# A change to a kernel

A Trainium2 kernel in raw Bass. Each change is traced through the code before it is run; then its result is given, and at the end why.

## The inputs

From the reference program:

~~~python
kernel_name = 'mk_decoder_postln_d1_seqx_r8_f6d164'
~~~

The reference program's inputs, by name, type and shape:

~~~text
x: float32 [64, 64, 128]
ctx_1024: float32 [64, 64, 128]
L0_attn_Wqkv: float32 [128, 384]
L0_attn_Wout: float32 [128, 128]
L0_xattn_Wq: float32 [128, 1024]
L0_xattn_bq: float32 [1024]
L0_xattn_Wk: float32 [128, 1024]
L0_xattn_bk: float32 [1024]
L0_xattn_Wv: float32 [128, 1024]
L0_xattn_bv: float32 [1024]
L0_xattn_Wu: float32 [1024, 128]
L0_xattn_bu: float32 [128]
L0_ffn_Wg: float32 [128, 8]
L0_ffn_Ws1: float32 [128, 256]
L0_ffn_Ws3: float32 [128, 256]
L0_ffn_Ws2: float32 [256, 128]
L0_ffn_We1: float32 [8, 128, 256]
L0_ffn_We3: float32 [8, 128, 256]
L0_ffn_We2: float32 [8, 256, 128]
~~~

## The kernel

This version passes the check below. Parts that the changes do not touch are left out, as marked.

~~~python
import math
from contextlib import ExitStack
import numpy as np
import concourse.bass as bass
from concourse import mybir
F32 = mybir.dt.float32
F32R = mybir.dt.float32r
I32 = mybir.dt.int32
ALU = mybir.AluOpType
ACT = mybir.ActivationFunctionType
AX = mybir.AxisListType
ds = bass.ds
P = 128
B, T, D = 64, 64, 128
PAIRS = B // 2
H = 16
HD = D // H
HK = 64
E, FF = 8, 256
EPS = 1e-5
FIRST_PAIRS = 4
MASKED = -1e30
SA_SCALE = 1.0 / math.sqrt(HD)
CA_SCALE = 1.0 / math.sqrt(HK)
SLOPES = [float(np.float32(2.0 ** (-8.0 * (h + 1) / H))) for h in range(H)]
def heads(ap):
# ... lines 27 to 33 stand in the diff
        def _(sp):
            load_first(sp)
        @block.vector
        def _(dve):
# ... lines 38 to 49 stand in the diff
                nc.vector.memset(t[:, :], value).then_inc(set_v, 1)
            dve.wait_ge(set_g, 5)
            nc.vector.tensor_reduce(head_mask[:, :], mask16[:, :].rearrange("p (g h) -> p h g", g=4),
                                    AX.X, ALU.add).then_inc(set_v, 1)
        @block.gpsimd
        def _(pool):
            for b in range(2):
                if b:
                    pool.wait_ge(set_g, 1)
                nc.gpsimd.iota(rel_i[64 * b:64 * b + 64, :], pattern=[[1, T]], base=0,
                               channel_multiplier=-1).then_inc(set_g, 1)
            pool.wait_ge(set_v, 3)
            pool.wait_ge(set_g, 2)
            nc.gpsimd.affine_select(out=ident[:, :], in_=ident[:, :], compare_op=ALU.not_equal, fill=1.0,
                                    base=0, pattern=[[-1, P]], channel_multiplier=1).then_inc(set_g, 1)
            nc.gpsimd.affine_select(out=mask16[:, :], in_=mask16[:, :], compare_op=ALU.is_ge, fill=0.0,
                                    base=0, pattern=[[-HD, H]], channel_multiplier=1).then_inc(set_g, 1)
# ... lines 67 to 73 stand in the diff
    km = sb("sa_km", [P, 2, 4, T])
    logit = sb("sa_logit", [P, H * T])
    under = sb("sa_under", [P, H * T])
# ... lines 77 to 93 stand in the diff
        return not isinstance(i, int) or i > back
    def pipeline(eng, body):
        for i in range(5):
            body(i)
        with eng.Fori(5, PAIRS - 1) as i:
            body(i)
        for i in range(PAIRS - 1, PAIRS + 4):
            body(i)
    with nc.Block() as block:
        @block.sync
        def _(sp):
            load_rest(sp)
        @block.tensor
        def _(pe):
            pe.wait_ge(w_in, 32)
            def body(i):
                if has(i, 0):
                    pe.wait_ge(s["xs"], i + 1)
# ... lines 112 to 117 stand in the diff
                    if later(i, 1):
                        pe.wait_ge(s["logit"], i * 2 - 2)
                    for g in range(4):
                        for b in range(2):
                            ins = nc.tensor.matmul(ps_s[g // 2][64 * b:64 * b + 64, 256 * (g % 2):256 * (g % 2) + 256],
                                                   qm[:, g, 64 * b:64 * b + 64],
                                                   km[:, b, :, :].rearrange("p h k -> p (h k)"), start=True, stop=True)
# ... lines 125 to 131 stand in the diff
                                        ident[:, :]).then_inc(s["ot_ps"], 1)
                if has(i, 0):
                    pe.wait_ge(s["xt"], i + 1)
                    if later(i, 0):
                        pe.wait_ge(s["qm"], i)
                        pe.wait_ge(s["km"], i)
                    for n in range(2):
                        nc.tensor.matmul(ps_qkv[:, P * n:P * n + P], wqkv[:, D * n:D * n + D], xt[:, :, 0, :],
                                         start=True, stop=True)
                    for b in range(2):
                        ins = nc.tensor.matmul(ps_x[:, P * (2 + b):P * (3 + b)],
# ... lines 143 to 160 stand in the diff
                    nc.tensor.matmul(ps_o[:, P:2 * P], ot[:, :], wout[:, :], start=True, stop=True).then_inc(s["y_ps"], 1)
                if has(i, 2):
                    for half in range(2):
                        pe.wait_ge(s["prob"], i * 2 - 3 + half)
                        if later(i, 2):
                            pe.wait_ge(s["pt"], i * 2 - 5 + half)
                        for j in range(4):
                            ins = nc.tensor.transpose(ps_p[half][:, P * j:P * j + P],
                                                      prob[:, P * (4 * half + j):P * (4 * half + j + 1)], ident[:, :])
                        ins.then_inc(s["pt_ps"], 1)
            pipeline(pe, body)
        @block.vector
        def _(dve):
            def copy_x(i):
                nc.vector.tensor_scalar(xs[:, :].unsqueeze(1), act[:, ds(i, 1), :], 1.0, None,
                                        ALU.mult).then_inc(s["xs"], 1)
            dve.wait_ge(x_in, 16)
            copy_x(0)
            def body(i):
                if has(i, 0) and has(i, -1):
                    dve.wait_ge(s["xt_ps"], i + 1)
# ... lines 182 to 187 stand in the diff
                    for half in range(2):
                        dve.wait_ge(s["score"], i * 2 - 1 + half)
                        if half == 0 and later(i, 1):
                            dve.wait_ge(s["shift"], i - 1)
                        nc.vector.tensor_tensor(heads(logit[:, 512 * half:512 * half + 512]),
                                                heads(ps_s[half][:, :]), table[:, 8 * half:8 * half + 8, :],
                                                ALU.add).then_inc(s["logit"], 1)
                if has(i, 0):
                    dve.wait_ge(s["qkv"], i + 1)
                    if later(i, 0):
                        dve.wait_ge(s["score"], i * 2)
                    nc.vector.tensor_tensor(km[:, :, :, :],
                                            ps_qkv[:, P:2 * P].rearrange("p (b k) -> p b k", b=2).unsqueeze(2)
                                            .broadcast_to((P, 2, 4, T)),
                                            head_mask[:, :].unsqueeze(1).unsqueeze(3).broadcast_to((P, 2, 4, T)),
                                            ALU.mult).then_inc(s["km"], 1)
                    nc.vector.tensor_tensor(qm[:, :, :], ps_qkv[:, 0:P].unsqueeze(1).broadcast_to((P, 4, P)),
                                            over_keys(quad_scale[:, :], P), ALU.mult).then_inc(s["qm"], 1)
# ... lines 206 to 226 stand in the diff
                                            ps_o[:, P:2 * P].unsqueeze(1), ALU.add).then_inc(s["y"], 1)
                    dve.wait_ge(s["y"], i - 3)
                    nc.vector.bn_stats(stats[:, ds(i - 4, 1), :], act[:, ds(i - 4, 1), :]).then_inc(s["st"], 1)
            pipeline(dve, body)
        @block.gpsimd
        def _(pool):
            def shift(i):
                pool.wait_ge(s["top"], i + 1)
                if later(i, 0):
                    pool.wait_ge(s["prob"], i * 2)
                nc.gpsimd.tensor_tensor(heads(under[:, :]), heads(logit[:, :]), over_keys(top[:, :]),
                                        ALU.subtract).then_inc(s["shift"], 1)
            for b in range(2):
                if b:
                    pool.wait_ge(s["causal"], 1)
                part = table[64 * b:64 * b + 64, :, :]
                nc.gpsimd.affine_select(out=part, in_=part, compare_op=ALU.is_ge, fill=MASKED,
# ... lines 244 to 258 stand in the diff
            def body(i):
                if has(i, 3):
                    for half in range(2):
                        actv.wait_ge(s["pt_ps"], i * 2 - 5 + half)
                        if half == 0 and later(i, 3):
                            actv.wait_ge(s["av"], i - 3)
                        nc.scalar.activation(pt[:, 4 * half:4 * half + 4, :].rearrange("p j q -> p (j q)"),
                                             ps_p[half][:, :], ACT.Copy).then_inc(s["pt"], 1)
                if has(i, 0):
                    actv.wait_ge(s["xt_ps"], i + 1)
                    if later(i, 0):
                        actv.wait_ge(s["qkv"], i)
                    nc.scalar.activation(xt[:, :, :, :],
                                         ps_x[:, 0:P].rearrange("p (b t) -> p b t", b=2).unsqueeze(2)
                                         .broadcast_to((P, 2, 2, T)), ACT.Copy).then_inc(s["xt"], 1)
                if has(i, 2):
                    actv.wait_ge(s["shift"], i - 1)
                    if later(i, 2):
                        actv.wait_ge(s["pt_ps"], i * 2 - 4)
                    for half in range(2):
                        part = slice(512 * half, 512 * half + 512)
                        nc.scalar.activation(prob[:, part], under[:, part], ACT.Exp).then_inc(s["prob"], 1)
                if has(i, 4):
                    actv.wait_ge(s["ot_ps"], i - 3)
                    if later(i, 4):
                        actv.wait_ge(s["y_ps"], i - 4)
# ... lines 285 to 298 stand in the diff
    tr = [sb(f"ab_tr{n}", [P, H // 2, P]) for n in range(3)]
    corr = sb("ab_corr", [P, H // 2])
    bk2 = sb("ab_bk2", [P, H // 2, 2])
    ln, ln_rstd = sem("ln1_var"), sem("ln1_rstd")
    even, odd = stats[:, :, 1], stats[:, :, 4]
    tr_ps, tr_act, tr_dve, corr_d, wq_ok = (sem("ab_" + n) for n in ("tr_ps", "tr_act", "tr_dve", "corr", "wq"))
    prod_ps, prod_hi, prod_lo, vec_ps, vec_ok = (sem("ab_" + n) for n in ("prod_ps", "hi", "lo", "vec_ps", "vec"))
    TURN = (0, 2, 1)
    fills = [(n, h2, 4 * half) for n in (1, 0) for half in range(2) for h2 in range(2)]
    def dest(pair, h2, j0):
        return pair[:, :, :].rearrange("c (j h) e -> c j h e", h=2)[:, j0:j0 + 4, h2, :]
    with nc.Block() as block:
        @block.sync
        def _(sp):
            first_context(sp)
        @block.gpsimd
        def _(pool):
            zero_cpad()
            pool.wait_ge(ln, 7)
            nc.gpsimd.tensor_tensor(rstd[:, :], var[:, :], power[:, :], ALU.pow).then_inc(ln_rstd, 1)
        @block.tensor
        def _(pe):
            for f in range(6):
                if f % 2 == 0:
                    pe.wait_ge(w_in[TURN[f // 2]], 16)
                if f >= 4:
                    pe.wait_ge((tr_act, tr_dve)[f % 2], (f - 4) // 2 + 1)
                for j in range(4):
                    c = P * (4 * (f % 2) + j)
                    ins = nc.tensor.transpose(ps[f % 4][:, P * j:P * j + P], raw[TURN[f // 2]][:, c:c + P],
                                              ident[:, :])
                ins.then_inc(tr_ps, 1)
            pe.wait_ge(w_in[3], 16)
            pe.wait_ge(tr_act, 2)
            pe.wait_ge(tr_dve, 2)
            for k, (n, h2, j0) in enumerate(fills):
                if k == 4:
                    pe.wait_ge(b_in, 80)
                    for j in range(8):
                        nc.tensor.matmul(ps[3][:, 0:1], wu[:, j, :], bv[:, j:j + 1], start=(j == 0), stop=(j == 7))
# ... lines 339 to 343 left out
                r = slice(64 * h2, 64 * h2 + 64)
                left, right = ((tr[1], tr[0]), (tr[2], wu))[n]
                for j in range(4):
                    ins = nc.tensor.matmul(ps[4 + k % 4][:, P * j:P * j + P], left[r, j0 + j, :], right[r, j0 + j, :],
# ... lines 348 to 350 left out
            for j in range(8):
                ins = nc.tensor.matmul(ps[0][:, 2 * j:2 * j + 2], tr[0][:, j, :], bk2[:, j, :], start=True, stop=True)
            ins.then_inc(vec_ps, 1)
        @block.scalar
        def _(actv):
            actv.preload_act_table(ACT.Exp)
            for n in range(3):
                actv.wait_ge(tr_ps, 2 * n + 1)
                nc.scalar.activation(tr[TURN[n]][:, 0:4, :].rearrange("p j e -> p (j e)"), ps[2 * n % 4][:, :],
                                     ACT.Copy).then_inc(tr_act, 1)
            for k, (n, h2, j0) in enumerate(fills):
                actv.wait_ge(prod_ps, k + 1)
                nc.scalar.activation(dest((a_hi, n_hi)[n], h2, j0), ps[4 + k % 4][:, :].rearrange("c (j e) -> c j e", j=4),
                                     ACT.Copy).then_inc(prod_hi, 1)
        @block.vector
        def _(dve):
            nc.vector.tensor_tensor(mean[:, :], even, odd, ALU.add).then_inc(ln, 1)
            nc.vector.tensor_tensor(rstd[:, :], even, odd, ALU.subtract).then_inc(ln, 1)
            nc.vector.tensor_tensor(var[:, :], stats[:, :, 2], stats[:, :, 5], ALU.add).then_inc(ln, 1)
            dve.wait_ge(ln, 3)
            nc.vector.tensor_scalar(mean[:, :], mean[:, :], 0.5, None, ALU.mult).then_inc(ln, 1)
            nc.vector.tensor_tensor(rstd[:, :], rstd[:, :], rstd[:, :], ALU.mult).then_inc(ln, 1)
            nc.vector.tensor_scalar(var[:, :], var[:, :], 1.0 / D, EPS, ALU.mult, ALU.add).then_inc(ln, 1)
            dve.wait_ge(ln, 6)
            nc.vector.scalar_tensor_tensor(out=var[:, :], in0=rstd[:, :], scalar=0.25, in1=var[:, :],
                                           op0=ALU.mult, op1=ALU.add).then_inc(ln, 1)
            def transposed(n):
                dve.wait_ge(tr_ps, 2 * n + 2)
                nc.vector.tensor_copy(tr[TURN[n]][:, 4:8, :].rearrange("p j e -> p (j e)"),
                                      ps[(2 * n + 1) % 4][:, :]).then_inc(tr_dve, 1)
# ... lines 381 to 385 left out
            for h2 in range(2):
                r = slice(64 * h2, 64 * h2 + 64)
                nc.vector.tensor_copy(bk2[r, :, h2], bk[r, :]).then_inc(vec_ok, 1)
# ... lines 389 to 396 left out
            nc.vector.tensor_scalar(corr[:, :], corr[:, :], CA_SCALE / D, None, ALU.mult).then_inc(corr_d, 1)
            dve.wait_ge(corr_d, 3)
            nc.vector.scalar_tensor_tensor(out=tr[0][:, :, :], in0=tr[0][:, :, :], scalar=CA_SCALE,
                                           in1=over_keys(corr[:, :], D), op0=ALU.mult, op1=ALU.add).then_inc(wq_ok, 1)
            for k, (n, h2, j0) in enumerate(fills):
                dve.wait_ge(prod_hi, k + 1)
                hi = dest((a_hi, n_hi)[n], h2, j0)
                nc.vector.tensor_tensor(dest((a_lo, n_lo)[n], h2, j0), ps[4 + k % 4][:, :].rearrange("c (j e) -> c j e", j=4),
                                        hi.bitcast(F32), ALU.subtract).then_inc(prod_lo, 1)
            dve.wait_ge(vec_ps, 1)
            nc.vector.tensor_copy(b_vec[:, :], ps[0][:, 0:H]).then_inc(vec_ok, 1)
            nc.vector.tensor_tensor(y_bias[:, :], ps[3][:, 0:1], bu[:, :], ALU.add).then_inc(vec_ok, 1)
STEPS = PAIRS // 2
TILES = 4
GROUPS = PAIRS // TILES
# ... lines 412 to 414 left out
def load_cn(nc, sp, ctx, cn, cn_in, i):
    sp.dma_start(cn[:, :, :], ctx.rearrange("(i b) k d -> (b k) i d", b=2)[:, ds(i * 2, 2), :]).then_inc(cn_in, 16)
def load_cpad(nc, sp, ctx, cpad, cpad_in, i):
    for half in range(2):
        sp.dma_start(cpad[64 * half:64 * half + 64, :, half, :],
                     ctx.rearrange("b k d -> k b d")[:, ds(i * 4, 4), :]).then_inc(cpad_in, 16)
def cross_attention(nc, sem, sb, ps, ctx, cn, cpad, cn_in, cpad_in, act, mean, rstd, ident, a_hi, a_lo, b_vec, n_hi, n_lo, y_bias,
                    power, eps, one, ff, ff_hi, ff_lo, wg, g, x0_hi, x0_lo, wt_dram,
# ... lines 423 to 426 left out
    keys = sb("ca_keys", [P, H, 2 * P])
    prob = [sb(f"ca_prob{n}", [P, H * T]) for n in range(2)]
    top, rsum = sb("ca_top", [P, 2, H]), sb("ca_rsum", [P, 2, H])
    pt_hi, pt_lo = ([sb(f"ca_pt_{part}{n}", [P, H // 2, P], F32R) for n in range(2)] for part in ("hi", "lo"))
    c_hi, c_lo = (sb("ca_c_" + part, [P, 4, 2, D], F32R) for part in ("hi", "lo"))
    r_hi, r_lo = sb("ca_r_hi", [P, H, 2 * P], F32R), sb("ca_r_lo", [P, H, 2 * P], F32R)
# ... lines 433 to 439 left out
    ring = (ps[0:2], ps[2:4])
    ps_s, ps_y, ps_t = ps[4:6], ps[6], ps[7]
    early = slice(0, EARLY)
    g = {**g, **{n: keys[:, k, :].rearrange("p (t e) -> p t e", e=E) for k, n in enumerate(SCRATCH)}}
    sel_rows = (slice(0, P), slice(P, EARLY * E))
    s = {n: sem("ca_" + n) for n in (
        "xn", "xs", "t_ps", "xt", "ct_hi", "ct_lo", "g_ps", "g_act", "g_dve",
        "score", "top", "shift", "exp", "sum", "rsum", "norm", "pt_ps", "pt_hi", "pt_lo", "c_hi", "c_lo",
        "r_ps", "r_hi", "r_lo", "y_ps", "yt", "yt_ps", "y", "st", "var", "eps", "rstd", "x2", "xa", "w_in", "w_hi", "w_lo",
        "x2_ps", "x2t", "l_ps", "logits", "l_exp", "keep", "gates", "wt_ps", "wt",
        "x0_ps", "x0_hi", "x0_lo")}
    order = [("pt", 0), ("g", 0), ("r", 0), ("r", 2), ("g", 1), ("pt", 1), ("g", 2), ("g", 3), ("r", 4), ("r", 6)]
    def free(pe, which, pos, i):
        def exists(kind, i):
            return not isinstance(i, int) or (i < STEPS if kind == "g" else i >= 1) and i >= 0
        back, at = i, pos - 2
        while True:
            if at < 0:
                back, at = back - 1, at + len(order)
            if isinstance(back, int) and back < 0:
# ... lines 460 to 487 left out
    with nc.Block() as block:
        @block.sync
        def _(sp):
            def expert_weights(w1, w3, w2):
                for n, w in enumerate((w1, w3)):
                    sp.dma_start(w_raw[:, n, :].unsqueeze(1), w).then_inc(s["w_in"], 16)
                sp.dma_start(w_raw[:, 2, :].rearrange("p (c d) -> p c d", d=D).unsqueeze(1), w2).then_inc(s["w_in"], 16)
# ... lines 495 to 516 left out
        def _(pe):
# ... lines 518 to 544 left out
            def scores(i, p):
# ... lines 546 to 549 left out
                if p or past(i, 0):
                    pe.wait_ge(s["shift"], i * 2 + p)
# ... lines 552 to 557 left out
            def transpose_prob(i, p):
                pe.wait_ge(s["norm"], i * 2 - 2 + p + 1)
                for which in range(2):
# ... lines 561 to 565 left out
                    ins.then_inc(s["pt_ps"], 1)
            def values(i, p):
                if p == 0:
                    pe.wait_ge(s["c_lo"], i)
                for n in range(4):
                    b, half, which = n // 2, n % 2, n % 2
# ... lines 572 to 581 left out
            def output(i, part):
# ... lines 583 to 592 left out
                if part:
                    ins.then_inc(s["y_ps"], 1)
            def transpose_x2(i):
                pe.wait_ge(s["x2"], i * 2 - 4)
                pe.wait_ge(s["yt"], min(i - 1, STEPS) if isinstance(i, int) else i - 1)
# ... lines 598 to 606 left out
            def transpose_out(i):
                pe.wait_ge(s["yt"], i - 1)
                pe.wait_ge(s["xt"], i + 1 if not isinstance(i, int) else min(i + 1, STEPS))
                pe.wait_ge(s["ct_lo"], i + 1 if not isinstance(i, int) else min(i + 1, STEPS))
# ... lines 611 to 651 left out
            def first_x2():
                pe.wait_ge(s["xa"], TILES // 2)
                pe.wait_ge(s["shift"], STEPS * 2)
# ... lines 655 to 667 left out
        def _(dve):
            def normalise(i):
                if past(i, 0):
                    dve.wait_ge(s["t_ps"], i)
                for p in range(2):
                    nc.vector.tensor_scalar(xs[:, p, :].unsqueeze(1), act[:, ds(i * 2 + p, 1), :],
                                            mean[:, ds(i * 2 + p, 1)], rstd[:, ds(i * 2 + p, 1)],
                                            ALU.subtract, ALU.mult).then_inc(s["xs"], 1)
                dve.wait_ge(s["xs"], i * 2 + 2)
                nc.vector.tensor_scalar(act[:, ds(i * 2, 2), :], xs[:, :, :], 1.0, None, ALU.mult).then_inc(s["xn"], 1)
            def x2(i):
                dve.wait_ge(s["rstd"], i + 1)
                for p in range(2):
                    nc.vector.tensor_scalar(y[:, p, :], y[:, p, :], moments[:, p, 0:1], y_rstd[:, p:p + 1],
                                            ALU.subtract, ALU.mult).then_inc(s["x2"], 1)
            def softmax_in(i, p):
                for half in range(2):
                    dve.wait_ge(s["score"], i * 4 + 2 * p + half + 1)
                    nc.vector.tensor_reduce(top[:, p, 8 * half:8 * half + 8], heads(ps_s[half][:, :]), AX.X,
                                            ALU.max).then_inc(s["top"], 1)
                for half in range(2):
                    dve.wait_ge(s["top"], i * 4 + 2 * p + half + 1)
# ... lines 690 to 692 left out
                ins.then_inc(s["shift"], 1)
            def softmax_sum(i, p):
                dve.wait_ge(s["exp"], i * 2 + p + 1)
                nc.vector.tensor_reduce(rsum[:, p, :], heads(prob[p][:, :]), AX.X, ALU.add).then_inc(s["sum"], 1)
                dve.wait_ge(s["sum"], i * 2 + p + 1)
                nc.vector.reciprocal(rsum[:, p, :], rsum[:, p, :]).then_inc(s["rsum"], 1)
# ... lines 699 to 706 left out
            def values_low(i, p, ns):
                for n in ns:
                    b, half = n // 2, n % 2
# ... lines 710 to 715 left out
            def keys_in(i, ns):
                for n in ns:
# ... lines 718 to 721 left out
                    nc.vector.tensor_tensor(keys[:, h:h + 2, :],
                                            ring[1][position("g", n) % 2][:, :].rearrange("p (h k) -> p h k", h=2),
                                            over_keys(b_vec[:, h:h + 2], 2 * P), ALU.add).then_inc(s["g_dve"], 1)
# ... lines 725 to 735 left out
            def body(i):
# ... lines 737 to 756 left out
                if out:
                    dve.wait_ge(s["y"], i - 1)
                    for p in range(2):
                        nc.vector.bn_stats(y_stats[:, p, :], y[:, p, :]).then_inc(s["st"], 1)
                if now:
                    keys_in(i, (2, 3))
                if out:
                    dve.wait_ge(s["st"], i * 2 - 2)
# ... lines 765 to 774 left out
                if gates:
                    dve.wait_ge(s["l_ps"], i - 2)
                    nc.vector.tensor_scalar(g["gate"][:, ds(i * 2 - 6, 2), :],
                                            ps_y[:, 2 * P:2 * P + 2 * E].rearrange("p (t e) -> p t e", e=E), 1.0, None,
                                            ALU.mult).then_inc(s["logits"], 1)
# ... lines 780 to 804 left out
        def _(actv):
            def context_high(i):
# ... lines 807 to 809 left out
                nc.scalar.activation(ct_hi[:, :], ps_t[:, 2 * P:4 * P], ACT.Copy).then_inc(s["ct_hi"], 1)
            def exps(i, p):
                actv.wait_ge(s["shift"], i * 2 + p + 1)
                nc.scalar.activation(prob[p][:, :], prob[p][:, :], ACT.Exp).then_inc(s["exp"], 1)
            def transposed_prob(i, p):
                if past(i, 1):
                    actv.wait_ge(s["r_ps"], i * 8 - 16 + 4 * p + 4)
                for which in range(2):
                    actv.wait_ge(s["pt_ps"], i * 4 - 4 + 2 * p + which + 1)
                    nc.scalar.activation(pt_hi[p][:, 4 * which:4 * which + 4, :].rearrange("p j q -> p (j q)"),
                                         ring[which][position("pt", p) % 2][:, :], ACT.Copy).then_inc(s["pt_hi"], 1)
            def c_high(i):
# ... lines 822 to 824 left out
                nc.scalar.activation(c_hi[:, :, :, :], cpad[:, :, :, :], ACT.Copy).then_inc(s["c_hi"], 1)
            def values_high(i, p):
                for n in range(4):
                    b, half = n // 2, n % 2
# ... lines 829 to 831 left out
                    nc.scalar.activation(r_hi[:, :, c:c + T].rearrange("p (j h) q -> p j h q", h=2)[:, :, half, :],
                                         bank[:, :].rearrange("p (j q) -> p j q", q=T), ACT.Copy).then_inc(s["r_hi"], 1)
# ... lines 834 to 841 left out
            def body(i):
# ... lines 843 to 845 left out
                if out:
                    actv.wait_ge(s["y_ps"], i - 1)
# ... lines 848 to 853 left out
                if now:
# ... lines 855 to 858 left out
                    nc.scalar.activation(xt[:, :, :], ps_t[:, 0:2 * P].rearrange("p (i d) -> p i d", i=2),
                                         ACT.Copy, bias=1.0).then_inc(s["xt"], 1)
# ... lines 861 to 864 left out
                if gates:
                    actv.wait_ge(s["x2_ps"], i - 2)
                    nc.scalar.activation(x2t[:, :], ps_y[:, 2 * P:4 * P], ACT.Copy).then_inc(s["x2t"], 1)
# ... lines 868 to 873 left out
                if isinstance(i, int) and i == STEPS:
                    actv.wait_ge(s["x0_ps"], 1)
                    nc.scalar.activation(x0_hi[:, :], ps_s[1][:, :], ACT.Copy).then_inc(s["x0_hi"], 1)
# ... lines 877 to 890 left out
        def _(pool):
            def norm(i, p):
                pool.wait_ge(s["rsum"], i * 2 + p + 1)
                nc.gpsimd.tensor_tensor(heads(prob[p][:, :]), heads(prob[p][:, :]), over_keys(rsum[:, p, :]),
                                        ALU.mult).then_inc(s["norm"], 1)
            def keep_x2(i):
                pool.wait_ge(s["x2"], i * 2 + 2)
                nc.gpsimd.tensor_tensor(act[:, ds(i * 2, 2), :], y[:, :, :],
                                        one[:, 0:2].unsqueeze(2).broadcast_to((P, 2, D)), ALU.mult).then_inc(s["xa"], 1)
# ... lines 900 to 903 left out
            def y_scale(i):
                pool.wait_ge(s["var"], i * 2 + 2)
                nc.gpsimd.tensor_tensor(y_rstd[:, :], moments[:, :, 1], eps[:, 0:y_rstd.shape[1]],
                                        ALU.add).then_inc(s["eps"], 1)
                pool.wait_ge(s["eps"], i + 1)
                nc.gpsimd.tensor_tensor(y_rstd[:, :], y_rstd[:, :], power[:, 0:y_rstd.shape[1]],
                                        ALU.pow).then_inc(s["rstd"], 1)
            def cut(e):
                raw, hi, lo = w_raw[:, :, :].unsqueeze(2), w_hi[:, :, ds(e, 1), :], w_lo[:, :, ds(e, 1), :]
                pool.wait_ge(s["w_in"], e * 48 + 48)
                nc.gpsimd.tensor_tensor(hi, raw, one[:, 0:3].unsqueeze(2).unsqueeze(3).broadcast_to((P, 3, 1, FF)),
                                        ALU.mult).then_inc(s["w_hi"], 1)
# ... lines 916 to 952 left out
    then(nc.vector.scalar_tensor_tensor(out=flat(chosen[:, r, :]), in0=flat(g["count"][:, r, :]), scalar=1.0,
                                        in1=flat(chosen[:, r, :]), op0=ALU.is_equal, op1=ALU.mult))
# ... lines 955 to 962 left out
    then(nc.vector.scalar_tensor_tensor(out=rest, in0=sel, scalar=-4.0, in1=gate,
                                        op0=ALU.mult, op1=ALU.add))
# ... lines 965 to 974 left out
def experts(nc, sem, sb, ps, act, ident, power, eps, w1, w3, w2, g, x0_hi, x0_lo, wt_dram, wt_stored, out):
# ... lines 976 to 988 left out
    ps_1, ps_3, ps_y, ps_t, ps_x, ps_w = ps[0:2], ps[2:4], ps[4], ps[5], ps[6], ps[7]
    s = {n: sem("ff_" + n) for n in ("u1", "u3", "silu", "mul", "gate", "hi", "lo", "down", "y_ps", "yt", "yt_ps",
                                     "y", "st", "var", "eps", "rstd", "x3", "stored", "xs",
                                     "xt_ps", "x_hi", "x_lo", "gates", "wt_ps", "wt")}
    gate_in = [sem(f"ff_gate_in{e}") for e in range(E)]
# ... lines 994 to 1004 left out
    with nc.Block() as block:
        @block.sync
        def _(sp):
# ... lines 1008 to 1010 left out
            def store(i):
                sp.wait_ge(s["x3"], i * TILES + TILES)
                sp.dma_start(out[:, ds(i * TILES, TILES), :], y[:, :, :]).then_inc(s["stored"], 16)
# ... lines 1014 to 1027 left out
        def _(pe):
# ... lines 1029 to 1050 left out
            def late_weights():
                pe.wait_ge(s["gates"], GATE_STEPS)
                nc.tensor.transpose(ps_w[0:TILES * E, 0:P], flat(g["sel"][:, late, :]),
                                    ident[:, :]).then_inc(s["wt_ps"], 1)
# ... lines 1055 to 1091 left out
        def _(actv):
            def high(i, u):
# ... lines 1094 to 1099 left out
                nc.scalar.activation(h_hi[:, u % KEEP, :], hidden[:, u % 3, :], ACT.Copy).then_inc(s["hi"], 1)
            def x_high(i):
                actv.wait_ge(s["xt_ps"], i)
                nc.scalar.activation(x_hi[:, ds(i - 1, 1), :], ps_x[:, :].unsqueeze(1), ACT.Copy).then_inc(s["x_hi"], 1)
            def output(count):
                actv.wait_ge(s["down"], count * UNITS)
                nc.scalar.activation(yt[:, :], ps_y[:, :], ACT.Copy, scale=1.0 / 3.0).then_inc(s["yt"], 1)
# ... lines 1107 to 1128 left out
        def _(dve):
# ... lines 1130 to 1134 left out
            def add_out(i):
                dve.wait_ge(s["yt_ps"], i + 1)
                nc.vector.tensor_tensor(y[:, :, :], act[:, ds(i * TILES, TILES), :],
                                        ps_t[:, :].rearrange("p (t d) -> p t d", t=TILES), ALU.add).then_inc(s["y"], 1)
            def statistics(i):
                dve.wait_ge(s["y"], i + 1)
                for t in range(TILES):
                    nc.vector.bn_stats(y_stats[:, t, :], y[:, t, :]).then_inc(s["st"], 1)
# ... lines 1143 to 1145 left out
            def x3(i):
                dve.wait_ge(s["rstd"], i + 1)
                for t in range(TILES):
                    nc.vector.tensor_scalar(y[:, t, :], y[:, t, :], moments[:, t, 0:1], y_rstd[:, t:t + 1],
                                            ALU.subtract, ALU.mult).then_inc(s["x3"], 1)
            def fixed(i):
                if not isinstance(i, int) or i > 1:
                    dve.wait_ge(s["xt_ps"], i - 1)
                nc.vector.tensor_scalar(xs[:, :, :], act[:, ds(i * TILES, TILES), :], 1.0, None,
                                        ALU.mult).then_inc(s["xs"], 1)
            def x_low(i):
                dve.wait_ge(s["x_hi"], i)
                nc.vector.tensor_tensor(x_lo[:, ds(i - 1, 1), :], ps_x[:, :].unsqueeze(1),
                                        x_hi[:, ds(i - 1, 1), :].bitcast(F32), ALU.subtract).then_inc(s["x_lo"], 1)
# ... lines 1160 to 1166 left out
            def body(i, first):
                for u in range(UNITS):
# ... lines 1169 to 1173 left out
                    if u == OUT_AT + 3 and not first:
                        dve.wait_ge(s["st"], i * TILES)
                    nc.vector.tensor_tensor(hidden[:, u % 3, :], gated[:, u % 2, :], ps_3[u % 2][:, :],
                                            ALU.mult).then_inc(s["mul"], 1)
# ... lines 1178 to 1194 left out
            def tail():
# ... lines 1196 to 1199 left out
                dve.wait_ge(s["st"], GROUPS * TILES)
# ... lines 1201 to 1206 left out
        def _(pool):
            def y_scale(i):
                pool.wait_ge(s["var"], i * TILES + TILES)
                nc.gpsimd.tensor_tensor(y_rstd[:, :], moments[:, :, 1], eps[:, 0:y_rstd.shape[1]],
                                        ALU.add).then_inc(s["eps"], 1)
                pool.wait_ge(s["eps"], i + 1)
                nc.gpsimd.tensor_tensor(y_rstd[:, :], y_rstd[:, :], power[:, 0:y_rstd.shape[1]],
                                        ALU.pow).then_inc(s["rstd"], 1)
            def body(i, first):
                for u in range(2, UNITS):
# ... lines 1217 to 1222 left out
                    nc.gpsimd.tensor_tensor(hidden[:, u % 3, :], hidden[:, u % 3, :], gates[:, e, :],
                                            ALU.mult).then_inc(s["gate"], 1)
            whole(pool, body, lambda: y_scale(GROUPS - 1))
def decoder_layer(nc, i, out, wt_dram):
    with ExitStack() as whole:
        def allocator(ctx):
            return lambda name, shape, dt=F32: ctx.enter_context(nc.sbuf_tensor(name, shape, dt))
        def sem(name):
            return whole.enter_context(nc.semaphore(name))
        sb = allocator(whole)
        g = gate_tensors(sb)
        x0_hi, x0_lo = (sb(n, [P, TILES * P], F32R) for n in ("x0_hi", "x0_lo"))
        ps = [whole.enter_context(nc.psum_tensor(f"bank{n}", [P, 512], F32)) for n in range(8)]
        act = sb("act", [P, PAIRS, D])
        stats = sb("stats", [P, PAIRS, 6])
        mean, var, rstd, power = (sb(n, [P, PAIRS]) for n in ("mean", "var", "rstd", "power"))
        eps, one = sb("eps", [P, TILES]), sb("one", [P, TILES])
        ident = sb("ident", [P, P])
# ... lines 1241 to 1243 left out
        sa_w_in, x_in, x_rest, ab_b_in, wt_stored, cn_in, cpad_in, cpad_zero = (
            sem(n) for n in ("sa_w_in", "x_in", "x_rest", "ab_b_in", "wt_stored", "cn_in", "cpad_in", "cpad_zero"))
        ab_w_in = [sem(f"ab_w_in{n}") for n in range(4)]
        with ExitStack() as before_experts:
            sb2 = allocator(before_experts)
            a_hi, a_lo, n_hi, n_lo = (sb2(n, [P, H, P], F32R) for n in ("a_hi", "a_lo", "n_hi", "n_lo"))
            b_vec, y_bias = sb2("b_vec", [P, H]), sb2("y_bias", [P, 1])
            cn = sb2("ca_cn", [P, 2, D])
            cpad = sb2("ca_cpad", [P, 4, 2, D])
            with ExitStack() as before_cross:
                sb0 = allocator(before_cross)
                raw = [sb0("raw_" + n, [P, H * HK]) for n in ("Wq", "Wk", "Wv")]
                wu = sb0("Wu", [P, H // 2, D])
                bq, bk, bv = (sb0(n, [P, H // 2]) for n in ("bq", "bk", "bv"))
                bu = sb0("bu", [P, 1])
                with ExitStack() as phase:
                    sb1 = allocator(phase)
# ... lines 1261 to 1267 stand in the diff
                        sp.dma_start(wqkv[:, :], i["L0_attn_Wqkv"]).then_inc(sa_w_in, 16)
                        sp.dma_start(wout[:, :], i["L0_attn_Wout"]).then_inc(sa_w_in, 16)
                        sp.dma_start(act[:, FIRST_PAIRS:, :], x[:, FIRST_PAIRS:, :]).then_inc(x_rest, 16)
                    def load_rest(sp):
                        for n, name in enumerate(("Wq", "Wk", "Wv")):
                            sp.dma_start(raw[n][:, :], i["L0_xattn_" + name]).then_inc(ab_w_in[n], 16)
                        sp.dma_start(wu[:, :, :], i["L0_xattn_Wu"].rearrange("(j p) n -> p j n", p=P))\
                          .then_inc(ab_w_in[3], 16)
                        for t, name in ((bq, "bq"), (bk, "bk"), (bv, "bv")):
# ... lines 1277 to 1286 stand in the diff
                    load_cn(nc, sp, i["ctx_1024"], cn, cn_in, 0)
                    sp.wait_ge(cpad_zero, 1)
                    load_cpad(nc, sp, i["ctx_1024"], cpad, cpad_in, 0)
                with ExitStack() as inner:
                    absorb_weights(nc, sem, allocator(inner), ps, raw, wu, bq, bk, bv, bu, ab_w_in, ab_b_in, ident,
                                   a_hi, a_lo, b_vec, n_hi, n_lo, y_bias, stats, mean, var, rstd, power,
                                   zero_cpad, first_context)
            cross_attention(nc, sem, sb2, ps, i["ctx_1024"], cn, cpad, cn_in, cpad_in, act, mean, rstd, ident,
                            a_hi, a_lo, b_vec, n_hi, n_lo, y_bias, power, eps, one, {n: i["L0_ffn_" + n] for n in (
                                "Ws1", "Ws3", "Ws2", "We1", "We3", "We2")}, ff_hi, ff_lo,
                            wg, g, x0_hi, x0_lo, wt_dram, wt_stored)
        with ExitStack() as phase:
            sb3 = allocator(phase)
            w1, w3, w2 = ((ff_hi[:, n, :], ff_lo[:, n, :]) for n in range(3))
            experts(nc, sem, sb3, ps, act, ident, power, eps, w1, w3, w2, g, x0_hi, x0_lo, wt_dram, wt_stored, out)
_INS = ["x", "ctx_1024", "L0_attn_Wqkv", "L0_attn_Wout", "L0_xattn_Wq", "L0_xattn_bq", "L0_xattn_Wk", "L0_xattn_bk",
        "L0_xattn_Wv", "L0_xattn_bv", "L0_xattn_Wu", "L0_xattn_bu", "L0_ffn_Wg", "L0_ffn_Ws1", "L0_ffn_Ws3",
        "L0_ffn_Ws2", "L0_ffn_We1", "L0_ffn_We3", "L0_ffn_We2"]
def kernel(**inputs):
# ... lines 1306 to 1309 left out
    for name in _INS:
        a = np.asarray(inputs[name])
        if name.endswith(("bq", "bk", "bv")):
            a = a.reshape(-1, P).T
        a = np.ascontiguousarray(a)
        arrays[f"in_{name}"] = a
        aps[name] = nc.dram_tensor(f"in_{name}", a.shape, mybir.dt.from_np(a.dtype), kind="ExternalInput").ap()
    out = nc.dram_tensor("out", (B, T, D), F32, kind="ExternalOutput").ap()
    wt_dram = nc.dram_tensor("gate_weights", (PAIRS, E, P), F32, kind="Internal").ap()
# ... lines 1319 to 1321 left out
~~~

## The check

Each version is built for the chip and then run in the instruction-level simulator with its race detector on. The run must end, and the outputs must be finite and agree with the reference within bounds. A version can fail by a data race, a semaphore race, a deadlock, NaN or inf, wrong values, a read of memory that it has not written, or a refusal by the build. The simulator fills memory that was never written with NaN and refuses most reads of bytes that still belong to an earlier tile.

## Change 1, to the kernel above

~~~diff
--- before.py
+++ after.py
@@ -27,7 +27,8 @@
     return ap.rearrange("p (h k) -> p h k", k=T)
 def over_keys(ap, n=T):
     return ap.unsqueeze(2).broadcast_to((ap.shape[0], ap.shape[1], n))
-def constants(nc, sem, load_first, ident, table, quad_scale, head_mask, rel_i, rel, mask16, power, eps, one):
+def constants(nc, sem, load_first, ident, table, quad_scale, head_mask, parity, rel_i, rel, mask16, power, eps,
+              one):
     set_v, set_g = sem("const_dve"), sem("const_pool")
     with nc.Block() as block:
         @block.sync
@@ -38,12 +39,15 @@
             nc.vector.memset(ident[:, :], 0.0).then_inc(set_v, 1)
             nc.vector.memset(mask16[:, :], 1.0).then_inc(set_v, 1)
             nc.vector.memset(quad_scale[:, :], 0.0).then_inc(set_v, 1)
-            dve.wait_ge(set_v, 3)
+            nc.vector.memset(parity[:, :], 0.0).then_inc(set_v, 1)
+            dve.wait_ge(set_v, 4)
+            for h2 in range(2):
+                nc.vector.memset(parity[64 * h2:64 * h2 + 64, h2:h2 + 1], 1.0).then_inc(set_v, 1)
             for g in range(4):
                 nc.vector.memset(quad_scale[32 * g:32 * g + 32, g:g + 1], SA_SCALE).then_inc(set_v, 1)
             dve.wait_ge(set_g, 2)
             nc.vector.tensor_copy(rel[:, :], rel_i[:, :]).then_inc(set_v, 1)
-            dve.wait_ge(set_v, 8)
+            dve.wait_ge(set_v, 11)
             for h in range(H):
                 nc.vector.tensor_scalar(table[:, h, :], rel[:, :], SLOPES[h], None, ALU.mult).then_inc(set_v, 1)
             for t, value in ((power, -0.5), (eps, EPS), (one, 1.0)):
@@ -67,7 +71,7 @@
             pool.wait_ge(set_g, 4)
             nc.gpsimd.affine_select(out=mask16[:, :], in_=mask16[:, :], compare_op=ALU.is_ge, fill=0.0,
                                     base=HD - 1, pattern=[[HD, H]], channel_multiplier=-1).then_inc(set_g, 1)
-def self_attention(nc, sem, sb, ps, load_rest, wqkv, wout, w_in, x_in, x_rest, act, stats, ident, table, quad_scale, head_mask, vx):
+def self_attention(nc, sem, sb, ps, load_rest, wqkv, wout, w_in, x_in, x_rest, act, stats, ident, table, quad_scale, head_mask, parity):
     xs = sb("sa_xs", [P, D])
     xt = sb("sa_xt", [P, 2, 2, T])
     qm = sb("sa_qm", [P, 4, P])
@@ -77,17 +81,20 @@
     prob = sb("sa_prob", [P, H * T])
     top = sb("sa_top", [P, H])
     pt = sb("sa_pt", [P, H // 2, P])
+    v_all = sb("sa_v_all", [P, PAIRS, 2 * H // 2, HD])
+    VW = 2 * HD
+    vx = sb("sa_vx", [P, 2 * H // 2, 2, VW])
+    av_t = sb("sa_av_t", [P, 2 * P])
     rsum = sb("sa_rsum", [P, H])
     o = sb("sa_o", [P, H, HD])
     ot = sb("sa_ot", [P, P])
     ps_x, ps_qkv, ps_s0, ps_s1, ps_p0, ps_p1, ps_av, ps_o = ps
     ps_p = (ps_p0, ps_p1)
     ps_s = (ps_s0, ps_s1)
-    av = ps_av[:, 0:8 * 2 * 2 * (HD + 1)].rearrange("p (j b h d) -> p j b h d", j=8, b=2, h=2)
+    av = ps_av[:, 2 * P:4 * P].rearrange("p (h d) -> p h d", h=H)
     s = {n: sem("sa_" + n) for n in (
         "xs", "xt_ps", "xt", "qkv", "qm", "km", "v", "score", "logit", "top", "shift", "prob",
-        "pt_ps", "pt", "av", "rsum", "o", "ot_ps", "ot", "y_ps", "y", "st", "causal", "vx_zero", "vx_one")}
-    SOON = 8
+        "pt_ps", "pt", "av", "rsum", "o", "ot_ps", "ot", "y_ps", "y", "st", "causal", "vx_fixed", "vx", "av_t", "av_ps")}
     def has(i, back):
         return not isinstance(i, int) or 0 <= i - back < PAIRS
     def later(i, back):
@@ -112,6 +119,12 @@
                     if later(i, 0):
                         pe.wait_ge(s["v"], i * 2)
                     nc.tensor.transpose(ps_x[:, 0:P], xs[:, :], ident[:, :]).then_inc(s["xt_ps"], 1)
+                if has(i, 4):
+                    pe.wait_ge(s["av_t"], i - 3)
+                    for half in range(2):
+                        ins = nc.tensor.transpose(ps_av[:, P * (2 + half):P * (3 + half)],
+                                                  av_t[:, P * half:P * half + P], ident[:, :])
+                    ins.then_inc(s["av_ps"], 1)
                 if has(i, 1):
                     pe.wait_ge(s["qm"], i)
                     pe.wait_ge(s["km"], i)
@@ -125,7 +138,7 @@
                         if g % 2:
                             ins.then_inc(s["score"], 1)
                 if has(i, 4):
-                    pe.wait_ge(s["o"], i * 2 - 6)
+                    pe.wait_ge(s["o"], i - 3)
                     if later(i, 4):
                         pe.wait_ge(s["y"], i - 4)
                     nc.tensor.transpose(ps_o[:, 0:P], o[:, :, :].rearrange("p h d -> p (h d)"),
@@ -143,18 +156,18 @@
                                                xt[:, b, :, :].rearrange("p c t -> p (c t)"),
                                                wqkv[:, 2 * D:3 * D], start=True, stop=True)
                     ins.then_inc(s["qkv"], 1)
-                if isinstance(i, int) and i == 3:
-                    pe.wait_ge(s["vx_one"], 2)
                 if has(i, 3):
-                    pe.wait_ge(s["v"], i * 2 - 4)
+                    pe.wait_ge(s["vx"], i - 2)
                     if later(i, 3):
-                        pe.wait_ge(s["o"], i * 2 - 6)
-                    for j in range(8):
-                        if j % 4 == 0:
-                            pe.wait_ge(s["pt"], i * 2 - 5 + j // 4)
-                        ins = nc.tensor.matmul(ps_av[:, 36 * j:36 * j + 36], pt[:, j, :],
-                                               vx[:, ds(i - 3, 1), j, :, :, :].rearrange("p i b h d -> p (i b h d)"),
-                                               start=True, stop=True)
+                        pe.wait_ge(s["o"], i - 3)
+                    for half in range(2):
+                        pe.wait_ge(s["pt"], i * 2 - 5 + half)
+                        for b in range(2):
+                            for j4 in range(4):
+                                ins = nc.tensor.matmul(
+                                    ps_av[32 * j4:32 * j4 + 32, P * half + T * b:P * half + T * b + T],
+                                    vx[:, 8 * b + 4 * half + j4, :, :].rearrange("p h d -> p (h d)"),
+                                    pt[:, 4 * half + j4, T * b:T * b + T], start=True, stop=True)
                     ins.then_inc(s["av"], 1)
                 if has(i, 4):
                     pe.wait_ge(s["ot"], i - 3)
@@ -182,6 +195,14 @@
                     if isinstance(i, int) and i + 1 == FIRST_PAIRS:
                         dve.wait_ge(x_rest, 16)
                     copy_x(i + 1)
+                if has(i, 4):
+                    dve.wait_ge(s["av_ps"], i - 3)
+                    nc.vector.reciprocal(rsum[:, :], av[:, :, HD]).then_inc(s["rsum"], 1)
+                    dve.wait_ge(s["rsum"], i - 3)
+                    if later(i, 4):
+                        dve.wait_ge(s["ot_ps"], i - 4)
+                    nc.vector.tensor_tensor(o[:, :, :], av[:, :, 0:HD], over_keys(rsum[:, :], HD),
+                                            ALU.mult).then_inc(s["o"], 1)
                 if isinstance(i, int) and i == 1:
                     dve.wait_ge(s["causal"], 2)
                 if has(i, 1):
@@ -206,21 +227,6 @@
                 if has(i, 1):
                     dve.wait_ge(s["logit"], i * 2)
                     nc.vector.tensor_reduce(top[:, :], heads(logit[:, :]), AX.X, ALU.max).then_inc(s["top"], 1)
-                if has(i, 3):
-                    dve.wait_ge(s["av"], i - 2)
-                    for b in range(2):
-                        r = slice(64 * b, 64 * b + 64)
-                        nc.vector.reciprocal(rsum[r, :].rearrange("p (j h) -> p j h", h=2),
-                                             av[r, :, b, :, HD]).then_inc(s["rsum"], 1)
-                    for b in range(2):
-                        r = slice(64 * b, 64 * b + 64)
-                        dve.wait_ge(s["rsum"], i * 2 - 5 + b)
-                        if b == 0 and later(i, 3):
-                            dve.wait_ge(s["ot_ps"], i - 3)
-                        nc.vector.tensor_tensor(
-                            o[r, :, :].rearrange("p (j h) d -> p j h d", h=2), av[r, :, b, :, 0:HD],
-                            rsum[r, :].rearrange("p (j h) -> p j h", h=2).unsqueeze(3).broadcast_to((64, 8, 2, HD)),
-                            ALU.mult).then_inc(s["o"], 1)
                 if has(i, 4):
                     dve.wait_ge(s["y_ps"], i - 3)
                     nc.vector.tensor_tensor(act[:, ds(i - 4, 1), :], act[:, ds(i - 4, 1), :],
@@ -244,15 +250,30 @@
                                         base=0, pattern=[[0, H], [-1, T]], channel_multiplier=1)\
                   .then_inc(s["causal"], 1)
             pool.wait_ge(s["causal"], 2)
-            nc.gpsimd.memset(vx[:, 0:SOON, :, :, :, :], 0.0).then_inc(s["vx_zero"], 1)
-            nc.gpsimd.memset(vx[:, SOON:, :, :, :, :], 0.0).then_inc(s["vx_zero"], 1)
-            for h2 in range(2):
-                pool.wait_ge((s["vx_zero"], s["vx_one"])[h2], 2 - h2)
-                nc.gpsimd.memset(vx[64 * h2:64 * h2 + 64, :, :, :, h2, HD], 1.0).then_inc(s["vx_one"], 1)
-            pool.wait_ge(s["vx_one"], 2)
+            nc.gpsimd.memset(vx[:, :, :, :], 0.0).then_inc(s["vx_fixed"], 1)
+            pool.wait_ge(s["vx_fixed"], 1)
+            nc.gpsimd.memset(vx[:, :, :, HD], 1.0).then_inc(s["vx_fixed"], 1)
+            pool.wait_ge(s["vx_fixed"], 2)
+            nc.gpsimd.tensor_tensor(vx[:, :, :, HD], vx[:, :, :, HD],
+                                    parity[:, :].unsqueeze(1).broadcast_to((P, H, 2)), ALU.mult).then_inc(s["vx_fixed"], 1)
+            pool.wait_ge(s["vx_fixed"], 3)
+            def spread(i):
+                pool.wait_ge(s["v"], i * 2 + 2)
+                if later(i, 0):
+                    pool.wait_ge(s["av"], i)
+                shape = (P, H, 2, HD)
+                nc.gpsimd.tensor_tensor(vx[:, :, :, 0:HD],
+                                        v_all[:, ds(i, 1), :, :].rearrange("p i n d -> p (i n) d").unsqueeze(2)
+                                        .broadcast_to(shape),
+                                        parity[:, :].unsqueeze(1).unsqueeze(3).broadcast_to(shape),
+                                        ALU.mult).then_inc(s["vx"], 1)
             shift(0)
-            with pool.Fori(1, PAIRS) as i:
+            shift(1)
+            spread(0)
+            with pool.Fori(2, PAIRS) as i:
                 shift(i)
+                spread(i - 1)
+            spread(PAIRS - 1)
         @block.scalar
         def _(actv):
             actv.preload_act_table(ACT.Exp)
@@ -285,14 +306,17 @@
                     nc.scalar.activation(ot[:, :], ps_o[:, 0:P], ACT.Copy).then_inc(s["ot"], 1)
                 if has(i, 0):
                     actv.wait_ge(s["qkv"], i + 1)
-                    if isinstance(i, int) and i in (0, 4):
-                        actv.wait_ge(s["vx_zero"], 1 + i // 4)
                     for h2 in range(2):
                         r = slice(64 * h2, 64 * h2 + 64)
                         nc.scalar.activation(
-                            vx[r, ds(i, 1), :, :, h2, 0:HD],
-                            ps_x[r, 2 * P:4 * P].rearrange("p (b j h d) -> p j b h d", b=2, j=8, h=2)[:, :, :, h2, :]
+                            v_all[r, ds(i, 1), :, :],
+                            ps_x[r, 2 * P:4 * P].rearrange("p (b j h d) -> p (b j) h d", b=2, j=8, h=2)[:, :, h2, :]
                             .unsqueeze(1), ACT.Copy).then_inc(s["v"], 1)
+                if has(i, 3):
+                    actv.wait_ge(s["av"], i - 2)
+                    if later(i, 3):
+                        actv.wait_ge(s["av_ps"], i - 3)
+                    nc.scalar.activation(av_t[:, :], ps_av[:, 0:2 * P], ACT.Copy).then_inc(s["av_t"], 1)
             pipeline(actv, body)
 def absorb_weights(nc, sem, sb, ps, raw, wu, bq, bk, bv, bu, w_in, b_in, ident, a_hi, a_lo, b_vec, n_hi, n_lo,
                    y_bias, stats, mean, var, rstd, power, zero_cpad, first_context):
@@ -1261,7 +1285,7 @@
                     wqkv, wout = sb1("sa_wqkv", [P, 3 * D]), sb1("sa_wout", [P, D])
                     table = sb1("table", [P, H, T])
                     quad_scale, head_mask = sb1("quad_scale", [P, 4]), sb1("head_mask", [P, 4])
-                    vx = sb1("vx", [P, PAIRS, 8, 2, 2, HD + 1])
+                    parity = sb1("parity", [P, 2])
                     rel_i, rel, mask16 = sb1("rel_i", [P, T], I32), sb1("rel", [P, T]), sb1("mask16", [P, H])
                     def load_first(sp):
                         sp.dma_start(act[:, 0:FIRST_PAIRS, :], x[:, 0:FIRST_PAIRS, :]).then_inc(x_in, 16)
@@ -1277,10 +1301,10 @@
                             sp.dma_start(t[:, :], i["L0_xattn_" + name]).then_inc(ab_b_in, 16)
                         sp.dma_start(bu[:, :], i["L0_xattn_bu"].rearrange("(p a) -> p a", a=1)).then_inc(ab_b_in, 16)
                         sp.dma_start(wg[:, :], i["L0_ffn_Wg"]).then_inc(ab_b_in, 16)
-                    constants(nc, sem, load_first, ident, table, quad_scale, head_mask, rel_i, rel, mask16, power, eps,
+                    constants(nc, sem, load_first, ident, table, quad_scale, head_mask, parity, rel_i, rel, mask16, power, eps,
                               one)
                     self_attention(nc, sem, sb1, ps, load_rest, wqkv, wout, sa_w_in, x_in, x_rest, act, stats, ident, table,
-                                   quad_scale, head_mask, vx)
+                                   quad_scale, head_mask, parity)
                 def zero_cpad():
                     nc.gpsimd.memset(cpad[:, :, :, :], 0.0).then_inc(cpad_zero, 1)
                 def first_context(sp):
~~~

### Trace

1. The diff, in order.
   - `constants`: new `parity` [128,2]; `set_v` waits go 3→4 and 8→11.
   - Self-attention buffers: `vx` shrinks to [128,16,2,16], and `v_all` [128,32,16,8] and `av_t` [128,256] are new. `av` becomes a view of `ps_av` columns 256:512. Semaphores `vx_zero`/`vx_one` go; `vx_fixed`, `vx`, `av_t`, `av_ps` come.
   - PE: two transposes of `av_t`, the `o` counts, and sixteen 32-row matmuls.
   - DVE: normalisation moves from `has(i, 3)` to `has(i, 4)`, earlier in the body.
   - Pool: `vx` setup, `spread`, loop from 2.
   - ACT: writes `v_all`, copies `av_t`.
   - Allocation: `vx` becomes `parity`.

2. `set_v` counts. Four memsets give 4, two parity writes 6, four `quad_scale` writes 10, and the `rel` copy 11. `dve.wait_ge(set_v, 11)` therefore covers `rel`. Does Pool's unchanged `wait_ge(set_v, 3)` still mean `ident` and `mask16`? Only DVE increments it, those two are the first two memsets, and the Trainium skill's PSUM page calls the VectorE queue strict FIFO. Yes. The parity writes sit behind `set_v >= 4`, so the zero fill precedes them.

3. Index meaning. `pt[:, j, q]` holds head 2j on partitions 0:64 and head 2j+1 on 64:128. `parity[64*h2:64*h2+64, h2]` is 1, elsewhere 0. ACT writes `v_all[r, i, (b j), :]` from `ps_x[r, 256:512]` at (b, j, h2, d); b has stride 128 and j stride 16 with count 8, so (b j) merges to 16. Shapes [64,1,16,8] agree. `spread` gives `vx[p, 8b+j, h2, d]` = v·parity, zero for the other head's partitions. Correct.

4. Product layout. The lhsT `vx[:, 8b+4half+j4]` is 128×32 and the rhs `pt[:, 4half+j4, 64b:64b+64]` is 128×64, so the output is 32×64 at partition 32·j4, columns 128·half+64b. The sixteen outputs fill 128 partitions × 256 columns. After the transposes, column 256+128·half+32·j4+16·h2+d equals 256+16·head+d, since head = 8half+2j4+h2. `av` as "(h d)" with h=16 has d=16; index `HD`=8 is the sum, 0:8 the values. Rows are (b,q), as `o` wants.

5. Uninitialised columns 9:16 of `vx`? `memset(vx[:, :, :, :], 0.0)` covers them. Then `vx_fixed` 1, the ones at index 8; 2, the multiplication by parity; 3, before any `spread`. Each step waits for the previous. `parity` is written in the earlier Block. All bytes have a writer.

6. Operand legality. Are output partitions 32·j4, including 96, allowed? The skill's TensorE page gives column tiles at 0/32/64/96, fixed by the output's start partition, with M=32; the operands start at partition 0. No explicit tile position is passed, nor for the scores at 64. Whether the builder infers 96 is not shown, so some risk remains. The skill's PSUM page lets different column tiles share one bank; all use the same rows. Every matmul has `start=True, stop=True`, so cleared bits harm nothing. Pool's operands are all SBUF. DVE's `o` multiplication has one PSUM input. `spread` patterns have three free dims, like `km`.

7. Bank `ps_av` conflicts: matmuls (PE), the copy (ACT), transposes (PE), reads (DVE). In body i, pair i-3's matmuls wait `o >= i-3`, meaning pair i-4's multiplication is finished, and the reciprocal before it through `rsum`. ACT waits `av >= i-2`. In body i+1 PE waits `av_t >= i-2` before the transposes. DVE waits `av_ps >= i-2` there. At i=3: no `o` wait, `av`=1, `av_t`=1; body 4: `av_ps`=1, `o`=1, then the next matmuls. At i=34: pair 31's matmuls wait `o >= 31`; body 35 ends with `o`=32. One chain, no two engines in the bank at once.

8. SBUF reuse.
   - `av_t`: ACT in body i waits `av_ps >= i-3`, so pair i-4 has been read.
   - `o`: rewritten only after `ot_ps >= i-4`, which is pair i-5's transpose; `later(i, 4)` starts at 5.
   - `rsum`: the reciprocal for pair i-4 follows `av_ps`, behind matmuls which waited for pair i-5's `o`. Closed.
   - `vx`: `spread(i)` waits `av >= i`, the reads of pair i-1, and `v >= 2i+2`, both ACT halves.
   - `pt`: ACT still waits `av >= i-3`.
   - `v_all`: each pair slot is written once, so no reuse.

9. Is there a deadlock between Pool's order and PE? Pool runs shift(0), shift(1), spread(0), then shift(i), spread(i-1) for 2..31, then spread(31). Body 3 of PE needs `vx >= 1`: shift(1) needs `top >= 2` (DVE body 2) and `prob >= 2` (ACT body 2, which needs only shift(0)). It proceeds. Generally, PE body i needs spread(i-3), which follows shift(i-2): `top >= i-1` from DVE body i-1 and `prob >= 2i-4` from ACT body i-1. spread(i-3) also needs `av >= i-3`, from PE body i-1. All earlier bodies. The end: spread(31) needs `v >= 64` and `av >= 31`, from PE body 33; body 34 then finds `vx`=32.

10. New waits at the front of bodies. PE body i waits `av_t >= i-3`, issued by ACT at the end of body i-1 after `av >= i-3`, which PE posted in body i-1. Does ACT's `av_t` copy in body i-1 block behind something PE posts only in body i? Its `ot_ps`, `qkv` and `av` all come from PE body i-1. PE's `v >= 2i` comes from ACT body i-1, before `av_t`. DVE body i waits `av_ps >= i-3`, early in PE body i, then posts `o`, which PE needs for the `ot` transpose after the scores; the scores need `logit >= 2i-2` from DVE body i-1. No cycle.

11. Removed waits. `vx_zero` on ACT guarded the old `vx`; ACT no longer writes it. PE's `vx_one` is replaced by the `vx` wait, behind `vx_fixed >= 3`. The `o` counts drop from two per pair to one, and both PE waits use i-3.

12. Space: the old `vx` took 36 KiB per partition; the new buffers take 16 + 2 + 1 KiB. It shrinks. Net two more semaphores.

13. Weighing. Layout, counts, reuse and progress all close. The riskiest new access is the shared `ps_av` bank, closed by `pe.wait_ge(s["o"], i - 3)` and `pe.wait_ge(s["av_t"], i - 3)`. The remaining doubt is builder acceptance of the output tile at partition 96. The forecast is a pass.

Verdict before the run: it passes the check (chance of passing: 80 in 100).

### Result

The version passed the check.

## Why change 1 passed

A near version failed with a data race:

~~~text
RaceCondition: Serialization hazard (Pool instruction with Q7 core 0 writing SBUF partitions 64-79 then Pool instruction with Q7 core 4 writing SBUF partitions 64-79): the earlier instruction is Pool instruction #12 and engine Pool is only synchronized with Pool instructions through #11 when the current instruction issues; two Q7 cores both reading, or both writing, the same 16 SBUF partitions at the same time can corrupt data and hang the Pool engine (seen on trn2 hardware). Make the Pool engine wait for the earlier instruction's completion before it issues the current one.
Earlier instruction:
[cut]
~~~

From that version to this one:

~~~diff
--- before.py
+++ after.py
@@ -250,4 +250,5 @@
                                         base=0, pattern=[[0, H], [-1, T]], channel_multiplier=1)\
                   .then_inc(s["causal"], 1)
+            pool.wait_ge(s["causal"], 2)
             nc.gpsimd.memset(vx[:, :, :, :], 0.0).then_inc(s["vx_fixed"], 1)
             pool.wait_ge(s["vx_fixed"], 1)
~~~

The easiest break is on Pool, where the new whole-tile `nc.gpsimd.memset(vx[:, :, :, :], 0.0)` follows the two `affine_select` calls on halves of `table`. The second half starts at partition 64. With cores counted from the start partition, core 0 writes partitions 64-79 there, while core 4 writes 64-79 in the memset that starts at 0. The tensors differ, so no byte is shared; the partitions are.

The unchanged line `pool.wait_ge(s["causal"], 2)` makes Pool wait until the second select is complete. The near version lacks exactly that line, and its message names core 0 then core 4, both writing partitions 64-79, with Pool synchronized only through #11. Instruction #12 is likely the second select and the later one the memset; the pair is cut from the message. #11 fits the first select, which the loop's `pool.wait_ge(s["causal"], 1)` covers.

The rule comes from the message; the Trainium skill's GPSIMD page agrees that consecutive Pool instructions are no barrier between cores. DVE's own `dve.wait_ge(s["causal"], 2)` does not hold Pool's issue. The later `vx` set-up, `spread` and `shift` all start at partition 0, so each core keeps its own partitions.

The `ps_av` bank is kept single-engine by the `av`, `av_t`, `av_ps` and `o` waits.

The trace in hindsight. Steps 7, 9 and 10 decided it: the `ps_av` chain, the Pool order and the front-of-body waits hold when recounted. No step looked at the hazard the near version exposes: step 5 orders the `vx` set-up through `vx_fixed` but does not mention `causal` before the first memset, so the pass was forecast with this risk unexamined.

Step 9 is false in "which needs only shift(0)": before its `Exp`, ACT body 2 also waits `xt_ps` at 3 and `qkv` at 2. The first comes from PE body 2 and the second from PE body 1, so the conclusion stands.

Step 6's open doubt, output tiles up to partition 96, is settled for the build and the simulator; a chip run is not run.

To carry over. When a whole-tile Pool instruction is placed after Pool instructions that start at partition 64, check that Pool waits for their completion, even where the tensors differ, because the same partitions then belong to another Q7 core.
